# A change to a kernel

A Trainium2 kernel in raw Bass. Each change is traced through the code before it is run; then its result is given, and at the end why.

## The inputs

The reference program's inputs, by name, type and shape:

~~~text
x: float32 [8, 256, 128]
ctx_1024: float32 [8, 1601, 128]
L0_attn_W_in: float32 [128, 644]
L0_attn_W_out: float32 [256, 128]
L0_attn_dt_bias: float32 [4]
L0_attn_A_log: float32 [4]
L0_attn_D_skip: float32 [4]
L0_attn_norm_weight: float32 [256]
L0_xattn_Wq: float32 [128, 128]
L0_xattn_bq: float32 [128]
L0_xattn_Wk: float32 [128, 8]
L0_xattn_bk: float32 [8]
L0_xattn_Wv: float32 [128, 8]
L0_xattn_bv: float32 [8]
L0_xattn_Wo: float32 [128, 128]
L0_xattn_bo: float32 [128]
L0_ffn_router: float32 [128, 8]
L0_ffn_experts_gate: float32 [8, 128, 64]
L0_ffn_experts_up: float32 [8, 128, 64]
L0_ffn_experts_down: float32 [8, 64, 128]
L0_ffn_shared_gate: float32 [128, 128]
L0_ffn_shared_up: float32 [128, 128]
L0_ffn_shared_down: float32 [128, 128]
~~~

## The kernel

This version passes the check below. Parts that the changes do not touch are left out, as marked.

~~~python
from contextlib import ExitStack
import numpy as np
import concourse.bass as bass
from concourse import mybir
B, L, D = 8, 256, 128
P = 128
CH = L // P
NT = B * CH
NH, HD, NS = 4, 64, 64
DI = NH * HD
PAIRS = 16
XH, DK = 16, 8
S = 1601
KT = -(-S // P)
SP = KT * P
TAIL = S - (KT - 1) * P
NE, ED, SD = 8, 64, 128
HT = (NE * ED + SD) // P
EPS = 1e-5
PARTS = 3
QK = PARTS * PARTS * DK
# ... lines 22 to 26 left out
SPANS = 4
SPAN = -(-S // SPANS)
# ... lines 29 to 34 left out
CST_IDENT, CST_GT, CST_LE, CST_FREQ, CST_RANK, CST_SEL, CST_W = 0, 128, 256, 384, 400, 408, 408 + 4 * 128
# ... lines 36 to 51 left out
class Steps:
    def __init__(self, eng, sem, index=0, per=0, settle=None):
        self.eng, self.sem, self.base, self.per, self.k, self.settle = eng, sem, index * per, per, 0, settle
    def __call__(self, ins):
        self.k += 1
        ins.then_inc(self.sem, 1)
        self.eng.wait_ge(self.sem, self.base + self.k)
        if self.settle:
            self.settle(self.eng)
    def end(self):
# ... lines 62 to 73 stand in the diff
          ("up_made", 2), ("up_used", 2), ("down_made", 0), ("out_made", 0))
TOP_SHIFT = 3
EB = 2
FINAL = 2
POOL_STEPS, MIX_STEPS, SQUARE_STEPS, MAX_STEPS = 8, 5, 1, 4
N_SMALL = 21
LN_STEPS, MID_E, MID_U, MID_DT, MID_CUM, K_STEPS = 5, 2, 3, 11, 15, 4
def layer_norm_sums(step, X, XC, SQ, st):
    ALU, AX = mybir.AluOpType, mybir.AxisListType
    v = step.eng
    step(v.reduce_sum(st[:, 0, :], X, axis=AX.X))
    step(v.tensor_scalar(st[:, 0, :], st[:, 0, :], -1.0 / D, None, ALU.mult))
    step(v.tensor_tensor(XC, X, bc(st[:, 0, :], 2, D), ALU.add))
    step(v.tensor_tensor(SQ, XC, XC, ALU.mult))
    step(v.reduce_sum(st[:, 1, :], SQ, axis=AX.X))
def bc(ap, axis, n):
    v = ap.unsqueeze(axis)
    shape = list(v.shape)
    shape[axis] = n
    return v.to_broadcast(shape)
def build(nc, x, ctx_1024, W_in, W_out, dt_bias, A_log, D_skip, norm_weight, Wq, bq, Wk, bk, Wv, bv, Wo, bo,
# ... lines 95 to 97 left out
    ds = bass.ds
    es = ExitStack()
    with es:
        def sb(name, shape, dt=f32):
            return es.enter_context(nc.sbuf_tensor(name, shape, dt))
        def sem(name):
            return es.enter_context(nc.semaphore(name))
        X = sb("X", [P, NT, D])
        Z = sb("Z", [P, NT, DI])
        XS = sb("XS", [P, NT, DI])
        BCD = sb("BCD", [P, NT, 2 * NS + NH])
        COS = sb("COS", [P, NT, NH, PAIRS])
        SIN = sb("SIN", [P, NT, NH, PAIRS])
        KSall = sb("KSall", [P, B, SP], bf16)
        Vall = sb("Vall", [P, B, KT, 32])
        ONall = sb("ONall", [P, NT, D])
        CST = sb("CST", [P, CST_W])
        identb = sb("identb", [P, P], bf16)
        selb = sb("selb", [PARTS * NE, HT - 1, P], bf16)
        bigb = sb("bigb", [P, NH, P], bf16)
        Win = sb("Win", [P, 2 * DI + 2 * NS + NH])
        Wout = sb("Wout", [P, 2, D])
# ... lines 120 to 122 left out
        WqS = sb("WqS", [P, D])
        bqS = sb("bqS", [P, 1])
        WkvS = sb("WkvS", [P, 32])
        bkvS = sb("bkvS", [P, 1])
        WoS = sb("WoS", [P, D])
        boS = sb("boS", [P, D])
# ... lines 129 to 131 left out
        WD = sb("WD", [P, HT, D])
        ident = CST[:, CST_IDENT:CST_IDENT + P]
# ... lines 134 to 137 left out
        st = sb("st", [P, 4, NT])
# ... lines 139 to 157 left out
        XC = scr([NT, D])
        SQ = scr([NT, D])
        CTX = [scr([KT, D]) for _ in range(2)]
        CTXT = scr([2048])
        xns = scr([CH, D])
        xnT = scr([CH, P])
        KVT = scr([512])
        KF = scr([16, DK])
        KR = scr([16, DK])
        KPt = [scr([16, DK], bf16) for _ in range(PARTS)]
        KST = scr([16, P], bf16)
# ... lines 169 to 210 left out
        assert taken[0] <= 2 * NT * D + B * L + 512 + PARTS * B * L // 2
        X3T = Z[:, 0:8, :].rearrange("p a b -> p (a b)")
        SG = Z[:, 8:12, :].rearrange("p a b -> p (a b)").rearrange("p (a b) -> p a b", b=512)
        Hb = XS[:, 0:10, :].rearrange("p a b -> p (a b)").rearrange("p (a b) -> p a b", b=512)
        T8 = XS[:, 10:16, :].rearrange("p a b -> p (a b)")
        LG, SH, KY, S1, S2_, PB = [T8[:, k * 128:(k + 1) * 128].rearrange("p (n e) -> p n e", e=NE) for k in range(6)]
        CP = T8[:, 768:768 + 256].bitcast(bf16).rearrange("p (n e) -> p n e", e=32)
# ... lines 218 to 220 left out
        CTs = Z[:, 12:16, :].rearrange("p a b -> p (a b)")[0:PARTS * NE, :].bitcast(bf16)
        PS = es.enter_context(nc.psum_tensor("PS", [P, 8, 512], f32))
# ... lines 223 to 248 left out
        def settle(eng):
            eng.sem_inc(S_("settled"), 1)
        q_dram = nc.dram_tensor("q_parts", (XH, PARTS, DK, B * L), bf16, kind="Internal").ap()
# ... lines 252 to 255 left out
        def bank(k):
            return PS[:, k, :]
        def bankb(k):
            return PS[:, k, :].bitcast(bf16)
        with nc.Block() as block:
            x_in, w_in, c_in, w_set = S_("x_in"), S_("w_in"), S_("c_in"), S_("w_set")
            zeroed, consts_cast = S_("zeroed"), S_("consts_cast")
            ctx_in = [S_("ctx_in0"), S_("ctx_in1")]
            ln_vec, ln_act = S_("ln_vec"), S_("ln_act")
            xn_made, xn_turned, xnT_saved = S_("xn_made"), S_("xn_turned"), S_("xnT_saved")
            projected = [S_("projected0"), S_("projected1")]
            z_saved = [S_("z_saved0"), S_("z_saved1")]
            bcd_saved = [S_("bcd_saved0"), S_("bcd_saved1")]
            ctx_turned = [S_(f"ctx_turned{q}") for q in range(4)]
            ctxT_saved = [S_(f"ctxT_saved{q}") for q in range(4)]
            kv_made, kv_saved, kv_turned, v_saved = S_("kv_made"), S_("kv_saved"), S_("kv_turned"), S_("v_saved")
            k_split, k_steps, k_stacked = S_("k_split"), S_("k_steps"), S_("k_stacked")
            ks_turned = [S_("ks_turned0"), S_("ks_turned1")]
# ... lines 274 to 279 stand in the diff
                sp.dma_start(CST[:, :], consts).then_inc(c_in, 16)
                sp.dma_start(Win[:, :], W_in).then_inc(w_in, 16)
                sp.wait_ge(zeroed, 1)
                def load_context(b, half):
                    main = ctx_1024[:, 0:(KT - 1) * P, :].rearrange("b (p j) d -> p b j d", p=P)
                    tail = ctx_1024[:, (KT - 1) * P:S, :].rearrange("b p d -> p b d")
                    sp.dma_start(CTX[half][:, 0:KT - 1, :].unsqueeze(1), main[:, ds(b, 1)]).then_inc(ctx_in[half], 16)
                    sp.dma_start(CTX[half][0:TAIL, KT - 1:KT, :], tail[:, ds(b, 1)]).then_inc(ctx_in[half], 16)
                load_context(0, 0)
                small = [(WkvS[:, 0:DK], Wk), (WkvS[:, DK:2 * DK], Wv)]
                small += [(bkvS[32 * j:32 * j + DK, :], col(bk)) for j in range(4)]
                small += [(bkvS[32 * j + DK:32 * j + 2 * DK, :], col(bv)) for j in range(4)]
# ... lines 292 to 296 left out
                for n, (to, what) in enumerate(small):
                    sp.dma_start(to, what).then_inc(w_set, 16)
                assert len(small) == N_SMALL
                load_context(1, 1)
                with sp.Fori(1, B // 2) as i:
                    for half in range(2):
                        sp.wait_ge(ctx_turned[3], 2 * i + half - 1)
                        load_context(2 * i + half, half)
                for k, (gate, up) in enumerate(((e_gate, e_up),)):
                    for to, what in ((WG, gate), (WU, up)):
                        sp.dma_start(to[:, 0:NE * ED].rearrange("p (e d) -> p e d", e=NE),
                                     what.rearrange("e h d -> h e d")).then_inc(w_set, 16)
                sp.dma_start(WG[:, NE * ED:], s_gate).then_inc(w_set, 16)
                sp.dma_start(WU[:, NE * ED:], s_up).then_inc(w_set, 16)
                sp.dma_start(WD[:, 0:HT - 1, :], e_down.rearrange("(k e) d h -> (e d) k h", e=2)).then_inc(w_set, 16)
                sp.dma_start(WD[:, HT - 1, :], s_down).then_inc(w_set, 16)
                sp.wait_ge(w_set, 16 * (N_SMALL + 6))
            @block.gpsimd
            def _(pool):
                g = Steps(pool, S_("pool_zeroes"))
                g(nc.gpsimd.memset(WkvS[:, :], 0.0))
                g(nc.gpsimd.memset(bkvS[:, :], 0.0))
                g(nc.gpsimd.memset(eps[:, :], EPS))
                for half in range(2):
                    g(nc.gpsimd.memset(CTX[half][64:P, KT - 1, :], 0.0))
                g(nc.gpsimd.memset(CTXT[:, SP:2048], 0.0))
                g(nc.gpsimd.memset(KST[:, :, :], 0.0))
                g(nc.gpsimd.memset(Vall[:, :, :, :], 0.0))
                g(nc.gpsimd.memset(KST[:, :, MROW:MROW + PARTS], 1.0))
                g(nc.gpsimd.memset(Vall[:, :, 0:KT - 1, DK:DK + 1], 1.0))
                g(nc.gpsimd.memset(Vall[0:TAIL, :, KT - 1:KT, DK:DK + 1], 1.0))
                nc.gpsimd.memset(KSall[:, :, S:SP], 0.0).then_inc(zeroed, 1)
                with pool.Fori(0, B) as b:
                    pool.wait_ge(k_split, b + 1)
                    pool.wait_ge(ks_turned[1], PRIME + b)
                    settle(pool)
                    for j in range(PARTS):
                        to = KST[:, :, 0:QK].rearrange("p t (j i d) -> p t j i d", i=PARTS, j=PARTS)[:, :, j, :, :]
                        last = nc.gpsimd.tensor_copy(to, bc(KPt[j], 2, PARTS))
                    last.then_inc(k_stacked, 1)
            @block.scalar
            def _(act):
                act.wait_ge(zeroed, 1)
                act.wait_ge(ln_vec, LN_STEPS)
# ... lines 341 to 367 stand in the diff
                m(nc.scalar.activation(hb[:, 1, :], hb[:, 1, :], ACT.Exp))
                act.wait_ge(mid_vec, MID_U)
                m(nc.scalar.activation(tm[:, 3, :], tm[:, 2, :], ACT.Ln))
                act.wait_ge(mid_vec, MID_CUM)
                m(nc.scalar.activation(EC[:, :, :], CUM[:, 1, :, :], ACT.Exp, scale=-1.0))
                for n, to in enumerate((SIN, COS)):
                    act.wait_ge(trig_arg, n + 1)
                    nc.scalar.activation(to[:, :, :, :], T2, ACT.Sin).then_inc(sin_made, 1)
                nc.scalar.activation(Z[:, :, :], Z[:, :, :], ACT.Silu).then_inc(z_gated, 1)
            @block.vector
            def _(dve):
                dve.wait_ge(c_in, 16)
                nc.vector.tensor_copy(identb[:, :], ident)
                nc.vector.tensor_copy(selb[:, :, :], CST[0:PARTS * NE, CST_SEL:CST_SEL + (HT - 1) * P]
                                      .rearrange("p (k r) -> p k r", k=HT - 1))
                nc.vector.tensor_scalar(bigb[:, :, :], bc(mask_gt, 1, NH), 30000.0, None, ALU.mult).then_inc(consts_cast, 1)
                dve.wait_ge(x_in, 16)
                v = Steps(dve, ln_vec)
# ... lines 386 to 435 stand in the diff
                dve.wait_ge(bcd_saved[0], PRIME + B)
                dve.wait_ge(bcd_saved[1], PRIME + B)
                m(nc.vector.tensor_tensor(raw, BCD[:, :, 2 * NS:], bc(hb[:, 0, :], 1, NT), ALU.add))
                m(nc.vector.scalar_tensor_tensor(tm[:, 0, :], flat, -1.0, flat, ALU.mult, ALU.min))
                assert m.k == MID_E
                dve.wait_ge(mid_act, 2)
                m(nc.vector.tensor_scalar(tm[:, 2, :], tm[:, 1, :], 1.0, None, ALU.add))
                assert m.k == MID_U
                m(nc.vector.tensor_scalar(tm[:, 4, :], tm[:, 2, :], -1.0, None, ALU.add))
                m(nc.vector.tensor_tensor(tm[:, 4, :], tm[:, 1, :], tm[:, 4, :], ALU.subtract))
                m(nc.vector.reciprocal(tm[:, 5, :], tm[:, 2, :]))
                m(nc.vector.tensor_tensor(tm[:, 4, :], tm[:, 4, :], tm[:, 5, :], ALU.mult))
# ... lines 448 to 450 left out
                m(nc.vector.tensor_tensor(DT[:, 1, :, :], raw, bc(hb[:, 1, :], 1, NT), ALU.mult))
# ... lines 452 to 456 left out
                m(nc.vector.tensor_scalar(CV[:, 0, :, 0, :], cum[:, 0, 0], -1.0, None, ALU.mult))
# ... lines 458 to 462 left out
                fr = freq.unsqueeze(1).unsqueeze(1).to_broadcast(shape)
                m(nc.vector.tensor_tensor(ANG, bc(CUM[:, 0, :, :], 3, PAIRS), fr, ALU.mult))
                for n, (turn, shift) in enumerate(((0.0, 0.0), (0.25, np.pi / 2))):
                    if n:
                        dve.wait_ge(sin_made, 1)
                    m(nc.vector.tensor_scalar(TR, ANG, float(0.5 / np.pi), turn, ALU.mult, ALU.add))
                    m(nc.vector.tensor_scalar(TR, TR, ROUND, ROUND, ALU.add, ALU.subtract))
                    m(nc.vector.scalar_tensor_tensor(T2, TR, -TWO_PI_HI, ANG, ALU.mult, ALU.add))
                    m(nc.vector.scalar_tensor_tensor(T2, TR, -TWO_PI_LO, T2, ALU.mult, ALU.add))
                    m(nc.vector.tensor_scalar(T2, T2, float(shift), PI, ALU.add, ALU.min))
                    nc.vector.tensor_scalar(T2, T2, -PI, None, ALU.max).then_inc(trig_arg, 1)
                    dve.wait_ge(trig_arg, n + 1)
                for k in range(2):
                    m(nc.vector.tensor_scalar(Wout[:, k, :], Wout[:, k, :], nw[:, k:k + 1], None, ALU.mult))
            @block.tensor
            def _(pe):
                pe.wait_ge(c_in, 16)
# ... lines 480 to 537 stand in the diff
                    last = nc.tensor.matmul(bank(0)[:, 64 * c:64 * c + 64], mask, rhs, start=True, stop=True)
                last.then_inc(cum_made, 1)
        with nc.Block() as block:
            mixer_zeroed = S_("mixer_zeroed")
            b_turned_in, b_plain, c_ready, dtx_made = S_("b_rotated"), S_("b_plain"), S_("c_ready"), S_("dtx_made")
            pool_steps, mix_steps, square_steps = S_("pool_steps"), S_("mix_steps"), S_("square_steps")
            seg_made = [S_("seg_made0"), S_("seg_made1")]
            btt_made, btt_saved, ctt_made, ctt_saved = S_("btt_made"), S_("btt_saved"), S_("ctt_made"), S_("ctt_saved")
            seg_summed = [S_("seg_summed0"), S_("seg_summed1")]
# ... lines 547 to 553 left out
            def rotate(eng, step, src, to, t1, t2, n, sem=None):
                sh = [P, CH, NH, PAIRS]
                pair = src[:, :, 0:2 * PAIRS].rearrange("p n (i two) -> p n two i", two=2)
                one, two = (pair[:, :, k, :].unsqueeze(2).to_broadcast(sh) for k in range(2))
# ... lines 558 to 561 left out
                step(eng.tensor_tensor(a, cos, one, ALU.mult))
                step(eng.tensor_tensor(c, sin, two, ALU.mult))
                step(eng.tensor_tensor(dst[:, :, :, :, 0], a, c, ALU.add))
                step(eng.tensor_tensor(a, cos, two, ALU.mult))
                step(eng.tensor_tensor(c, sin, one, ALU.mult))
                final = eng.tensor_tensor(dst[:, :, :, :, 1], a, c, ALU.subtract)
# ... lines 568 to 572 left out
            def _(pool):
                g = Steps(pool, S_("mixer_zeroes"))
# ... lines 575 to 578 left out
                def mixer(b, h):
                    p = Steps(pool, pool_steps, b, POOL_STEPS, settle)
                    n = ds(2 * b, CH)
                    Bp, Cp = BCD[:, n, PAIRS * 2:NS], BCD[:, n, NS + PAIRS * 2:2 * NS]
                    pool.wait_ge(state_made, PRIME + b - 1)
                    pool.wait_ge(btt_made, PRIME + b - 1)
                    settle(pool)
                    nc.gpsimd.tensor_copy(BT[h][:, :, :, PAIRS * 2:], bc(Bp, 2, NH)).then_inc(b_plain, 1)
                    pool.wait_ge(ctt_made, PRIME + b - 1)
                    settle(pool)
                    p(nc.gpsimd.tensor_copy(CT[h][:, :, :, PAIRS * 2:], bc(Cp, 2, NH)))
                    rotate(pool, p, BCD[:, n, NS:2 * NS], CT[h], c1, c2, n)
                    xs4 = XS[:, n, :].rearrange("p n (h e) -> p n h e", h=NH)
                    nc.gpsimd.tensor_tensor(CE[h], CT[h][:, 1, :, :], bc(EC[:, ds(2 * b + 1, 1), :].rearrange("p n h -> p (n h)"), 2, NS),
                                            ALU.mult).then_inc(c_ready, 1)
                    pool.wait_ge(y_made, PRIME + b - 1)
                    settle(pool)
                    p(nc.gpsimd.tensor_tensor(dtx[h], xs4, bc(DT[:, 0, n, :], 3, HD), ALU.mult))
                    nc.gpsimd.tensor_tensor(dtxe[h], dtx[h][:, 0], bc(EC[:, ds(2 * b, 1), :].rearrange("p n h -> p (n h)"), 2, HD),
                                            ALU.mult).then_inc(dtx_made, 1)
                    p.end()
# ... lines 600 to 603 left out
            def _(act):
                def save_btt(b, h):
                    act.wait_ge(btt_made, PRIME + b + 1)
                    act.wait_ge(products_made[1], PRIME + b - 1)
                    nc.scalar.copy(BTT[h], bank(B_TURN).rearrange("p (a t) -> p a t", t=P)).then_inc(btt_saved, 1)
                def save_ctt(b, h):
# ... lines 610 to 614 left out
                    nc.scalar.copy(z[64:P, :, :, 1, :], v[64:P]).then_inc(ctt_saved, 1)
# ... lines 616 to 637 left out
                def save_yt(b):
                    act.wait_ge(yt_made, PRIME + b + 1)
                    act.wait_ge(mix_out, PRIME + b)
                    nc.scalar.copy(YT, bank(B_TURN).rearrange("p (a t) -> p a t", t=P)).then_inc(yt_saved, 1)
# ... lines 642 to 644 left out
                def body(b, h, last=False):
                    save_state(b)
                    if not last:
                        ahead(b + 1, 1 - h)
                        for c in range(CH):
                            make_decays(b + 1, 1 - h, c)
                    square_y(b)
                    save_yt(b)
# ... lines 653 to 662 left out
            def _(dve):
# ... lines 664 to 672 left out
                def make_seg(b, c):
# ... lines 674 to 676 left out
                    nc.vector.tensor_tensor(SR[c], bc(mask_le, 1, NH), bc(adt, 2, P), ALU.mult).then_inc(seg_made[c], 1)
# ... lines 678 to 682 left out
                def gate_y(b):
# ... lines 684 to 694 left out
                    nc.vector.tensor_tensor(Y, Y, Z[:, n, :], ALU.mult).then_inc(y_gated, 1)
                def keep_raw(b):
# ... lines 697 to 701 left out
                    nc.vector.tensor_copy(XC[:, n, :], bank(C_TURN)[:, 0:L].rearrange("p (c d) -> p c d", c=CH)).then_inc(raw_saved, 1)
                def body(b, h, last=False):
                    if not last:
                        rotate_b(b + 1, 1 - h)
                    for c in range(CH):
                        mix(b, h, c)
                    if not last:
                        for c in range(CH):
                            make_seg(b + 1, c)
                    gate_y(b)
                    keep_raw(b)
# ... lines 713 to 722 left out
            def _(pe):
# ... lines 724 to 795 left out
                def body(b, h, last=False):
                    for c in range(CH):
                        products(b, h, c)
                    state(b, h)
                    if not last:
                        turn_b(b + 1, 1 - h)
                        turn_c(b + 1, 1 - h)
                    outputs(b, h)
                    if not last:
                        for c in range(CH):
                            sum_seg(b + 1, c)
                    turn_y(b, last)
                    project_y(b, last)
# ... lines 809 to 819 left out
        with nc.Block() as block:
# ... lines 821 to 840 left out
            def _(act):
# ... lines 842 to 848 left out
                for r in blocks:
                    act.wait_ge(normed_turned, r + 1)
                    nc.scalar.copy(xqT[:, r * TB:(r + 1) * TB], bank(r)).then_inc(normed_saved, 1)
            @block.vector
            def _(dve):
# ... lines 854 to 859 left out
                for r in blocks:
                    n = slice(4 * r, 4 * r + 4)
                    nc.vector.tensor_tensor(XC[:, n, :], XC[:, n, :], bc(st[:, 3, n], 2, D), ALU.mult).then_inc(normed, 1)
                m = Steps(dve, q_steps)
                for r in blocks:
# ... lines 865 to 870 left out
                    nc.vector.tensor_tensor(QP[:, 2, tok], QF, QP[:, 1, tok], ALU.subtract).then_inc(q_parts_made, 1)
# ... lines 872 to 882 left out
        with nc.Block() as block:
            q_stacked = [[S_(f"q_stacked{2 * par + g}") for g in range(2)] for par in range(2)]
            keys_max, keys_exp, values_ready = S_("keys_max"), S_("keys_exp"), S_("values_ready")
            unit_made = [S_(f"unit_made{k}") for k in range(SPANS)]
            unit_taken = [S_(f"unit_taken{k}") for k in range(SPANS)]
            max_steps, max_split, max_turned, max_saved, max_stacked = (
# ... lines 889 to 906 left out
            def _(sp):
                def stack_queries(b, g, par, b_before=None):
                    if b_before is not None:
                        sp.wait_ge(scored[1], PRIME + score_fill(b_before, g, KT, 1))
                    src = q_dram[g * GH:(g + 1) * GH, :, :, ds(L * b, L)].rearrange("h i d t -> (i d) h t")
                    for j in range(PARTS):
                        r = j * PARTS * DK
                        sp.dma_start(Qg[par][g][r:r + PARTS * DK, :].rearrange("p (h t) -> p h t", h=GH), src)\
                            .then_inc(q_stacked[par][g], 16)
# ... lines 916 to 919 left out
                def body(b, par, last=False, queries=True):
                    stack_maxima(b, 1, par)
                    if queries:
                        stack_queries(b + 2, 0, par, b)
                    if not last:
                        stack_maxima(b + 1, 0, 1 - par)
                    if queries:
                        stack_queries(b + 2, 1, par, b)
# ... lines 928 to 938 left out
            def _(act):
                def save_maxima(b, g):
                    act.wait_ge(max_turned, PRIME + 2 * b + g + 1)
                    act.wait_ge(max_stacked, PRIME + 16 * (2 * b + g))
                    nc.scalar.copy(MT[0:PARTS * NQ, :], bankb(AUX)[0:PARTS * NQ, 0:P]).then_inc(max_saved, 1)
# ... lines 944 to 949 left out
                def body(b, last=False):
                    for g in range(2):
                        for kt in range(KT):
                            exponentials(b, g, kt)
                            if kt == KT - FINAL and not (last and g):
                                save_maxima(*following(b, g))
# ... lines 956 to 960 left out
            def _(dve):
                def take_max(b, g, u):
                    qt, k = u // SPANS, u % SPANS
                    dve.wait_ge(unit_made[k], PRIME + (2 * b + g) * NQ + qt + 1)
                    nc.vector.tensor_reduce(NMX[:, k, qt:qt + 1], bank(UNIT + k)[:, 0:SPAN], axis=AX.X, op=ALU.max, negate=True)\
                        .then_inc(unit_taken[k], 1)
                def split_maxima(b, g):
                    m = Steps(dve, max_steps, 2 * b + g, MAX_STEPS)
                    for k in range(SPANS):
                        dve.wait_ge(unit_taken[k], PRIME + (2 * b + g + 1) * NQ)
                    dve.wait_ge(max_turned, PRIME + 2 * b + g)
# ... lines 972 to 976 left out
                    nc.vector.tensor_tensor(MP[:, 2, :], NR, MP[:, 1, :], ALU.subtract).then_inc(max_split, 1)
                    dve.wait_ge(max_split, PRIME + 2 * b + g + 1)
                def save_sums(b, g):
                    dve.wait_ge(summed[parity(g, KT - 1)], PRIME + sum_count(b, g, KT - 1) + 1)
# ... lines 981 to 993 left out
                def body(b, first=False, last=False):
                    for g in range(2):
                        for kt in range(KT):
                            todo = () if last and g else units(kt)
                            for k, u in enumerate(todo):
                                take_max(*following(b, g), u)
                                if k == 1 and kt == 0 and (g or not first):
                                    save_sums(*((b, 0) if g else (b - 1, 1)))
                            if last and g and kt == 0:
                                save_sums(b, 0)
                            if kt == 1 and (g or not first):
                                finish(*((b, 0) if g else (b - 1, 1)))
                        if not (last and g):
                            split_maxima(*following(b, g))
# ... lines 1008 to 1017 left out
            def _(pool):
                def keys_for_max(b):
                    for k in range(SPANS):
                        pool.wait_ge(unit_taken[k], PRIME + 2 * b * NQ)
                    settle(pool)
                    nc.gpsimd.tensor_copy(KSa[0:MROW, :], KSall[0:MROW, ds(b, 1), :].rearrange("p b s -> p (b s)"))\
                        .then_inc(keys_max, 1)
                def keys_for_exp(b, par):
                    pool.wait_ge(scored[1], PRIME + score_fill(b - 1, 0, 0, 0))
                    settle(pool)
                    nc.gpsimd.tensor_copy(KSb[par], KSall[:, ds(b, 1), :].rearrange("p b s -> p (b s)")).then_inc(keys_exp, 1)
                def values(b, par):
                    for r in range(2):
                        pool.wait_ge(summed[r], PRIME + KT * (b - 1))
                    settle(pool)
                    nc.gpsimd.tensor_copy(Vc[par], Vall[:, ds(b, 1), :, :].rearrange("p b k e -> p (b k) e")).then_inc(values_ready, 1)
# ... lines 1034 to 1037 left out
                nc.gpsimd.tensor_copy(KSb[0], KSall[:, 0, :]).then_inc(keys_exp, 1)
                nc.gpsimd.tensor_copy(Vc[0], Vall[:, 0, :, :]).then_inc(values_ready, 1)
# ... lines 1040 to 1044 left out
            def _(pe):
                def fill_unit(b, g, par, turn, u):
                    qt, k = u // SPANS, u % SPANS
                    pe.wait_ge(unit_taken[k], PRIME + (2 * b + g) * NQ + qt)
                    if u == 0:
                        pe.wait_ge(q_stacked[par][g], PRIME + 16 * PARTS * (turn + 1))
                        if g == 0:
                            pe.wait_ge(keys_max, PRIME + b)
                    at = min(k * SPAN, S - SPAN)
                    nc.tensor.matmul(bank(UNIT + k)[:, 0:SPAN], Qg[par][g][:, qt * P:(qt + 1) * P], KSa[:, at:at + SPAN],
                                     start=True, stop=True).then_inc(unit_made[k], 1)
                def turn_maxima(b, g):
                    pe.wait_ge(heads_out, PRIME + 2 * b + g - 1)
                    pe.wait_ge(max_split, PRIME + 2 * b + g + 1)
                    settle(pe)
                    nc.tensor.transpose(bankb(AUX)[0:PARTS * NQ, 0:P], MP.rearrange("p i q -> p (i q)"), identb[:, :])\
                        .then_inc(max_turned, 1)
                def score(b, g, par, kt, j):
                    pe.wait_ge(powered[j % 2], PRIME + score_fill(b, g, kt, j))
                    if kt == 0 and j == 0:
                        pe.wait_ge(max_stacked, PRIME + 16 * (2 * b + g + 1))
                        if g == 0:
                            pe.wait_ge(keys_exp, PRIME + b + 1)
                    nc.tensor.matmul(bank(RING + j % 2), KSb[par][:, kt * P:(kt + 1) * P], Qg[par][g][:, j * 512:(j + 1) * 512],
                                     start=True, stop=True).then_inc(scored[j % 2], 1)
                def weigh(b, g, par, kt):
                    for r in range(2):
                        pe.wait_ge(powered[r], PRIME + score_fill(b, g, kt, 2) + 1)
                    if kt == 0:
                        pe.wait_ge(sums_saved, PRIME + 2 * b + g)
                        if g == 0:
                            pe.wait_ge(values_ready, PRIME + b + 1)
# ... lines 1077 to 1086 left out
                def body(b, par, turn, first=False, last=False):
                    for g in range(2):
                        more = not (g == 1 and last)
                        after = following(b, g)
                        after_par, after_turn = (par, turn) if g == 0 else (1 - par, turn + par)
                        for kt in range(KT):
                            todo = list(units(kt)) if more else []
                            def maxima(first, n):
                                for u in todo[first:first + n]:
                                    fill_unit(*after, after_par, after_turn, u)
                            maxima(0, 1)
                            score(b, g, par, kt, 0)
                            maxima(1, 2)
                            score(b, g, par, kt, 1)
                            if kt:
                                weigh(b, g, par, kt - 1)
                            elif g:
                                weigh(b, 0, par, KT - 1)
                            elif not first:
                                weigh(b - 1, 1, 1 - par, KT - 1)
                            score(b, g, par, kt, 2)
                            maxima(3, 2)
                            score(b, g, par, kt, 3)
                            maxima(5, len(todo))
                            if kt == 1 and (g or not first):
                                finish(*((b, 0) if g else (b - 1, 1)))
                            if kt == KT - FINAL and more:
                                turn_maxima(*after)
# ... lines 1115 to 1128 left out
        with nc.Block() as block:
# ... lines 1130 to 1143 left out
            def _(sp):
                o = out.rearrange("b (c p) d -> p (b c) d", p=P)
                with sp.Fori(0, NT * P // TB) as q:
                    sp.wait_ge(out_made, PRIME + q + 1)
                    sp.dma_start(o[:, ds(4 * q, 4), :], X[:, ds(4 * q, 4), :]).then_inc(stored, 16)
                sp.wait_ge(stored, 16 * (NT * P // TB))
            @block.scalar
            def _(act):
                for r in blocks:
                    act.wait_ge(on_turned, r + 1)
                    nc.scalar.copy(X3T[:, r * TB:(r + 1) * TB], bank(r)).then_inc(onT_saved, 1)
# ... lines 1155 to 1158 left out
                for r in blocks:
                    act.wait_ge(x3_turned, r + 1)
                    nc.scalar.copy(X3T[:, r * TB:(r + 1) * TB], bank(r)).then_inc(x3_saved, 1)
# ... lines 1162 to 1164 left out
                nc.scalar.copy(CTs[:, :].rearrange("p (k t) -> p k t", k=2),
                               PS[0:PARTS * NE, 4:6, :].bitcast(bf16)).then_inc(coef_saved, 1)
# ... lines 1167 to 1172 left out
            def _(dve):
                nc.vector.tensor_tensor(X[:, :, :], X[:, :, :], bc(boS[:, :], 1, NT), ALU.add).then_inc(bias_added, 1)
# ... lines 1175 to 1184 left out
                for r in blocks:
                    n = slice(4 * r, 4 * r + 4)
                    nc.vector.tensor_tensor(XC[:, n, :], XC[:, n, :], bc(st[:, 3, n], 2, D), ALU.mult).then_inc(xn3_made, 1)
# ... lines 1188 to 1207 left out
                part = [CP[:, :, i * NE:(i + 1) * NE] for i in range(PARTS)]
# ... lines 1209 to 1211 left out
                nc.vector.tensor_tensor(part[2], CR, part[1], ALU.subtract).then_inc(coef_split, 1)
                with dve.Fori(0, NT * P // TB) as q:
                    dve.wait_ge(down_made, PRIME + q)
                    for k in range(HT):
# ... lines 1216 to 1218 left out
                        if k < HT - 1:
# ... lines 1220 to 1222 left out
                            nc.vector.tensor_tensor(Hb[:, k, :], Hb[:, k, :], bank(4 + par), ALU.mult).then_inc(up_used[par], 1)
                        else:
                            nc.vector.tensor_tensor(Hb[:, k, :], SG[:, par, :], bank(2 + par), ALU.mult).then_inc(up_used[par], 1)
# ... lines 1226 to 1298 left out
~~~

## The check

Each version is built for the chip and then run in the instruction-level simulator with its race detector on. The run must end, and the outputs must be finite and agree with the reference within bounds. A version can fail by a data race, a semaphore race, a deadlock, NaN or inf, wrong values, a read of memory that it has not written, or a refusal by the build. The simulator fills memory that was never written with NaN and refuses most reads of bytes that still belong to an earlier tile. The race detector takes semaphore waits and drains, with what follows from them, as order. Queue order serves between TensorE's matmuls and transposes, except in the row-tile case below; on another engine it does not order a compute instruction's write after an earlier compute instruction's read, whatever the distance. It also counts as data races, when nothing orders them, two engines on one PSUM bank and 32-partition quadrant, reads included; two matmuls from different row tiles of one tiling mode into one bank and quadrant; and two Pool instructions in which different Q7 cores both read or both write the same 16 partitions, the cores being counted from each operand's start partition. A wait on an engine's compute instruction covers its earlier compute instructions. Most reads of SBUF or PSUM bytes last written under another tensor's name are refused, padding included.

## Change 1, to the kernel above

~~~diff
--- before.py
+++ after.py
@@ -62,12 +62,13 @@
         assert self.k == self.per, (self.sem, self.k, self.per)
 PRIME = 2
 PRIMED = (("projected", 2), ("z_saved", 2), ("bcd_saved", 2), ("xnT_saved", 0), ("xn_turned", 0), ("ctxT_saved", 4),
-          ("kv_made", 0), ("kv_turned", 0), ("k_stacked", 0), ("ks_turned", 2), ("ks_saved", 2),
+          ("kv_made", 0), ("kv_turned", 0), ("v_saved", 0), ("k_stacked", 0), ("ks_turned", 2), ("ks_saved", 2),
           ("b_rotated", 0), ("b_plain", 0), ("c_ready", 0), ("dtx_made", 0), ("seg_made", 2), ("btt_made", 0),
           ("btt_saved", 0), ("ctt_made", 0), ("ctt_saved", 0), ("seg_summed", 2), ("decays_made", 2),
           ("products_made", 2), ("mixed", 2), ("state_made", 0), ("state_saved", 0), ("y_made", 0), ("y_read", 0),
           ("y_gated", 0), ("yt_made", 0), ("yt_saved", 0), ("mix_out", 0), ("raw_saved", 0), ("squared", 0),
-          ("q_stacked", 4), ("keys_max", 0), ("keys_exp", 0), ("values_ready", 0), ("unit_made", SPANS), ("unit_taken", SPANS), ("max_split", 0), ("max_turned", 0),
+          ("q_stacked", 4), ("keys_max", 0), ("keys_exp", 0), ("values_ready", 0),
+          ("unit_made", SPANS), ("unit_taken", SPANS), ("max_split", 0), ("max_turned", 0),
           ("max_saved", 0), ("max_stacked", 0), ("scored", 2), ("powered", 2), ("summed", 2), ("sums_saved", 0),
           ("sums_turned", 0), ("heads_out", 0),
           ("gate_made", 2), ("gate_used", 2),
@@ -274,6 +275,7 @@
             ks_saved = [S_("ks_saved0"), S_("ks_saved1")]
             mid_vec, mid_act, cum_made = S_("mid_vec"), S_("mid_act"), S_("cum_made")
             trig_arg, sin_made, z_gated = S_("trig_arg"), S_("sin_made"), S_("z_gated")
+            XN, ZX, BC, STACK, CTXB, KV = 0, (1, 2), (3, 3), 4, (5, 6), 7
             @block.sync
             def _(sp):
                 sp.dma_start(X[:, :, :], x.rearrange("b (c p) d -> p (b c) d", p=P)).then_inc(x_in, 16)
@@ -341,27 +343,31 @@
                 a = Steps(act, ln_act)
                 a(nc.scalar.activation(st[:, 2, :], st[:, 1, :], ACT.Ln, bias=eps[:, :], scale=1.0 / D))
                 a(nc.scalar.activation(st[:, 3, :], st[:, 2, :], ACT.Exp, scale=-0.5))
-                with act.Fori(0, B // 2) as i:
-                    for half in range(2):
-                        b = 2 * i + half
-                        act.wait_ge(xn_turned, PRIME + b + 1)
-                        act.wait_ge(projected[1], PRIME + b)
-                        nc.scalar.copy(xnT[:, :, :], bank(0)[:, 0:CH * P].rearrange("p (c t) -> p c t", c=CH))\
-                            .then_inc(xnT_saved, 1)
-                        for c in range(CH):
-                            act.wait_ge(projected[c], PRIME + b + 1)
-                            settle(act)
-                            n = ds(2 * b + c, 1)
-                            nc.scalar.copy(Z[:, n, :], bank(1 + 2 * c)[:, 0:DI].unsqueeze(1))
-                            nc.scalar.copy(XS[:, n, :], bank(1 + 2 * c)[:, DI:2 * DI].unsqueeze(1)).then_inc(z_saved[c], 1)
-                        if half == 0:
-                            act.wait_ge(w_set, 16 * N_SMALL)
-                        act.wait_ge(kv_made, PRIME + b + 1)
-                        act.wait_ge(kv_turned, PRIME + b)
-                        nc.scalar.activation(KVT[:, :], bank(7), ACT.Identity, bias=bkvS[:, :]).then_inc(kv_saved, 1)
-                        act.wait_ge(ks_turned[0], PRIME + b + 1)
+                def keep_stack(b):
+                    act.wait_ge(ks_turned[0], PRIME + b + 1)
+                    settle(act)
+                    nc.scalar.copy(KSall[:, ds(b, 1), 0:8 * P], bankb(STACK).unsqueeze(1)).then_inc(ks_saved[0], 1)
+                def body(b, first=False):
+                    act.wait_ge(xn_turned, PRIME + b + 1)
+                    act.wait_ge(projected[1], PRIME + b)
+                    nc.scalar.copy(xnT[:, :, :], bank(XN)[:, 0:CH * P].rearrange("p (c t) -> p c t", c=CH)).then_inc(xnT_saved, 1)
+                    for c in range(CH):
+                        act.wait_ge(projected[c], PRIME + b + 1)
                         settle(act)
-                        nc.scalar.copy(KSall[:, ds(b, 1), 0:8 * P], bankb(7).unsqueeze(1)).then_inc(ks_saved[0], 1)
+                        n = ds(2 * b + c, 1)
+                        nc.scalar.copy(Z[:, n, :], bank(ZX[c])[:, 0:DI].unsqueeze(1))
+                        nc.scalar.copy(XS[:, n, :], bank(ZX[c])[:, DI:2 * DI].unsqueeze(1)).then_inc(z_saved[c], 1)
+                    if first:
+                        act.wait_ge(w_set, 16 * N_SMALL)
+                    else:
+                        keep_stack(b - 1)
+                    act.wait_ge(kv_made, PRIME + b + 1)
+                    act.wait_ge(kv_turned, PRIME + b)
+                    nc.scalar.activation(KVT[:, :], bank(KV), ACT.Identity, bias=bkvS[:, :]).then_inc(kv_saved, 1)
+                body(0, first=True)
+                with act.Fori(1, B) as b:
+                    body(b)
+                keep_stack(B - 1)
                 m = Steps(act, mid_act)
                 act.wait_ge(mid_vec, MID_E)
                 m(nc.scalar.activation(tm[:, 1, :], tm[:, 0, :], ACT.Exp))
@@ -386,50 +392,60 @@
                 layer_norm_sums(v, X[:, :, :], XC, SQ, st)
                 assert v.k == LN_STEPS
                 dve.wait_ge(ln_act, 2)
-                with dve.Fori(0, B // 2) as i:
-                    for half in range(2):
-                        b = 2 * i + half
-                        dve.wait_ge(xn_turned, PRIME + b)
-                        n = ds(2 * b, CH)
-                        nc.vector.tensor_tensor(xns[:, :, :], XC[:, n, :], bc(st[:, 3, n], 2, D), ALU.mult).then_inc(xn_made, 1)
-                        def keep_ctxT(q, n):
-                            dve.wait_ge(ctx_turned[q], b + 1)
-                            dve.wait_ge(kv_made, PRIME + b)
-                            nc.vector.tensor_copy(CTXT[:, 512 * q:512 * q + n], bank(5 + q % 2)[:, 0:n]).then_inc(ctxT_saved[q], 1)
-                        def keep_bcd(c):
-                            dve.wait_ge(projected[c], PRIME + b + 1)
-                            settle(dve)
-                            nc.vector.tensor_copy(BCD[:, ds(2 * b + c, 1), :], bank(2 + 2 * c)[:, 0:2 * NS + NH].unsqueeze(1))\
-                                .then_inc(bcd_saved[c], 1)
-                        keep_ctxT(0, 512)
-                        keep_ctxT(1, 512)
-                        keep_bcd(0)
-                        keep_ctxT(2, 512)
-                        keep_ctxT(3, P)
-                        keep_bcd(1)
-                        k = Steps(dve, k_steps, b, K_STEPS)
-                        dve.wait_ge(kv_turned, PRIME + b + 1)
-                        if half == 0:
-                            dve.wait_ge(zeroed, 1)
-                        kv = bank(7).rearrange("p (s j e) -> p j s e", s=4, j=4)
-                        settle(dve)
-                        k(nc.vector.tensor_copy(KF.rearrange("p (j s) d -> p j s d", j=4), kv[:, :, :, 0:DK]))
-                        settle(dve)
-                        for j in range(3):
-                            nc.vector.tensor_copy(Vall[:, ds(b, 1), 4 * j:4 * j + 4, 0:DK], kv[:, j:j + 1, :, DK:2 * DK])
-                        nc.vector.tensor_copy(Vall[0:TAIL, ds(b, 1), KT - 1:KT, 0:DK], kv[0:TAIL, 3:4, 0:1, DK:2 * DK])\
-                            .then_inc(v_saved, 1)
-                        dve.wait_ge(k_stacked, PRIME + b)
-                        k(nc.vector.tensor_copy(KPt[0], KF))
-                        k(nc.vector.tensor_tensor(KR, KF, KPt[0], ALU.subtract))
-                        k(nc.vector.tensor_copy(KPt[1], KR))
-                        k.end()
-                        nc.vector.tensor_tensor(KPt[2], KR, KPt[1], ALU.subtract).then_inc(k_split, 1)
-                        dve.wait_ge(k_split, b + 1)
-                        dve.wait_ge(ks_turned[1], PRIME + b + 1)
-                        settle(dve)
-                        nc.vector.tensor_copy(KSall[:, ds(b, 1), 8 * P:S], bankb(7)[:, 0:S - 8 * P].unsqueeze(1))\
-                            .then_inc(ks_saved[1], 1)
+                def make_xn(b):
+                    dve.wait_ge(xn_turned, PRIME + b)
+                    n = ds(2 * b, CH)
+                    nc.vector.tensor_tensor(xns[:, :, :], XC[:, n, :], bc(st[:, 3, n], 2, D), ALU.mult).then_inc(xn_made, 1)
+                def keep_ctxT(b, q, n):
+                    dve.wait_ge(ctx_turned[q], b + 1)
+                    dve.wait_ge(kv_made, PRIME + b)
+                    nc.vector.tensor_copy(CTXT[:, 512 * q:512 * q + n], bank(CTXB[q % 2])[:, 0:n]).then_inc(ctxT_saved[q], 1)
+                def keep_bcd(b, c):
+                    dve.wait_ge(projected[c], PRIME + b + 1)
+                    settle(dve)
+                    nc.vector.tensor_copy(BCD[:, ds(2 * b + c, 1), :], bank(BC[c])[:, 0:2 * NS + NH].unsqueeze(1))\
+                        .then_inc(bcd_saved[c], 1)
+                def keep_stack(b):
+                    dve.wait_ge(ks_turned[1], PRIME + b + 1)
+                    settle(dve)
+                    nc.vector.tensor_copy(KSall[:, ds(b, 1), 8 * P:S], bankb(STACK)[:, 0:S - 8 * P].unsqueeze(1))\
+                        .then_inc(ks_saved[1], 1)
+                def body(b, first=False, last=False):
+                    keep_ctxT(b, 0, 512)
+                    keep_ctxT(b, 1, 512)
+                    keep_bcd(b, 0)
+                    keep_ctxT(b, 2, 512)
+                    keep_ctxT(b, 3, P)
+                    keep_bcd(b, 1)
+                    if not first:
+                        keep_stack(b - 1)
+                    if not last:
+                        make_xn(b + 1)
+                    k = Steps(dve, k_steps, b, K_STEPS)
+                    dve.wait_ge(kv_turned, PRIME + b + 1)
+                    if first:
+                        dve.wait_ge(zeroed, 1)
+                    kv = bank(KV).rearrange("p (s j e) -> p j s e", s=4, j=4)
+                    settle(dve)
+                    k(nc.vector.tensor_copy(KF.rearrange("p (j s) d -> p j s d", j=4), kv[:, :, :, 0:DK]))
+                    settle(dve)
+                    for j in range(3):
+                        nc.vector.tensor_copy(Vall[:, ds(b, 1), 4 * j:4 * j + 4, 0:DK], kv[:, j:j + 1, :, DK:2 * DK])
+                    nc.vector.tensor_copy(Vall[0:TAIL, ds(b, 1), KT - 1:KT, 0:DK], kv[0:TAIL, 3:4, 0:1, DK:2 * DK])\
+                        .then_inc(v_saved, 1)
+                    dve.wait_ge(k_stacked, PRIME + b)
+                    k(nc.vector.tensor_copy(KPt[0], KF))
+                    k(nc.vector.tensor_tensor(KR, KF, KPt[0], ALU.subtract))
+                    k(nc.vector.tensor_copy(KPt[1], KR))
+                    k.end()
+                    nc.vector.tensor_tensor(KPt[2], KR, KPt[1], ALU.subtract).then_inc(k_split, 1)
+                    dve.wait_ge(k_split, b + 1)
+                make_xn(0)
+                body(0, first=True)
+                with dve.Fori(1, B - 1) as b:
+                    body(b)
+                body(B - 1, last=True)
+                keep_stack(B - 1)
                 m = Steps(dve, mid_vec)
                 raw = DT[:, 0, :, :]
                 flat = raw.rearrange("p n h -> p (n h)")
@@ -480,58 +496,67 @@
                 pe.wait_ge(w_in, 16)
                 pe.wait_ge(consts_cast, 1)
                 pe.wait_ge(zeroed, 1)
-                with pe.Fori(0, B // 2) as i:
-                    for half in range(2):
-                        b = 2 * i + half
-                        def turn_ctx(q, n):
-                            if q < 2:
-                                pe.wait_ge(ctxT_saved[q + 2], PRIME + b)
-                            else:
-                                pe.wait_ge(ctxT_saved[q - 2], PRIME + b + 1)
-                            for t in range(n):
-                                last = nc.tensor.transpose(bank(5 + q % 2)[:, t * P:(t + 1) * P], CTX[half][:, 4 * q + t, :], ident)
-                            last.then_inc(ctx_turned[q], 1)
-                        def project(c):
-                            pe.wait_ge(xnT_saved, PRIME + b + 1)
-                            pe.wait_ge(z_saved[c], PRIME + b)
-                            pe.wait_ge(bcd_saved[c], PRIME + b)
-                            nc.tensor.matmul(bank(1 + 2 * c), xnT[:, c, :], Win[:, 0:2 * DI], start=True, stop=True)
-                            nc.tensor.matmul(bank(2 + 2 * c)[:, 0:2 * NS + NH], xnT[:, c, :], Win[:, 2 * DI:],
-                                             start=True, stop=True).then_inc(projected[c], 1)
-                        pe.wait_ge(xn_made, b + 1)
-                        pe.wait_ge(xnT_saved, PRIME + b)
-                        for c in range(CH):
-                            last = nc.tensor.transpose(bank(0)[:, c * P:(c + 1) * P], xns[:, c, :], ident)
-                        last.then_inc(xn_turned, 1)
-                        pe.wait_ge(ctx_in[half], 32 * (i + 1))
-                        turn_ctx(0, 4)
-                        turn_ctx(1, 4)
-                        project(0)
-                        turn_ctx(2, 4)
-                        turn_ctx(3, 1)
-                        project(1)
-                        if half == 0:
-                            pe.wait_ge(w_set, 16 * N_SMALL)
-                        for q in range(4):
-                            pe.wait_ge(ctxT_saved[q], PRIME + b + 1)
+                def turn_ctx(b, half, q, n):
+                    if q < 2:
+                        pe.wait_ge(ctxT_saved[q + 2], PRIME + b)
+                    else:
+                        pe.wait_ge(ctxT_saved[q - 2], PRIME + b + 1)
+                    for t in range(n):
+                        last = nc.tensor.transpose(bank(CTXB[q % 2])[:, t * P:(t + 1) * P], CTX[half][:, 4 * q + t, :], ident)
+                    last.then_inc(ctx_turned[q], 1)
+                def project(b, c):
+                    pe.wait_ge(xnT_saved, PRIME + b + 1)
+                    pe.wait_ge(z_saved[c], PRIME + b)
+                    pe.wait_ge(bcd_saved[c], PRIME + b)
+                    nc.tensor.matmul(bank(ZX[c]), xnT[:, c, :], Win[:, 0:2 * DI], start=True, stop=True)
+                    nc.tensor.matmul(bank(BC[c])[:, 0:2 * NS + NH], xnT[:, c, :], Win[:, 2 * DI:], start=True, stop=True)\
+                        .then_inc(projected[c], 1)
+                def turn_stack(b, part):
+                    if part == 0:
+                        pe.wait_ge(k_stacked, PRIME + b + 1)
                         pe.wait_ge(ks_saved[1], PRIME + b)
-                        for j in range(4):
-                            last = nc.tensor.matmul(PS[32 * j:32 * j + 32, 7, :], WkvS[:, :], CTXT[:, 512 * j:512 * j + 512],
-                                                    start=True, stop=True)
-                        last.then_inc(kv_made, 1)
-                        pe.wait_ge(kv_saved, b + 1)
-                        for t in range(4):
-                            last = nc.tensor.transpose(bank(7)[:, t * P:(t + 1) * P], KVT[:, t * P:(t + 1) * P], ident)
-                        last.then_inc(kv_turned, 1)
-                        pe.wait_ge(k_stacked, PRIME + b + 1)
-                        pe.wait_ge(v_saved, b + 1)
-                        for t in range(8):
-                            last = nc.tensor.transpose(bankb(7)[:, t * P:(t + 1) * P], KST[:, t, :], identb[:, :])
-                        last.then_inc(ks_turned[0], 1)
+                    else:
                         pe.wait_ge(ks_saved[0], PRIME + b + 1)
-                        for t in range(8, KT):
-                            last = nc.tensor.transpose(bankb(7)[:, (t - 8) * P:(t - 7) * P], KST[:, t, :], identb[:, :])
-                        last.then_inc(ks_turned[1], 1)
+                    for t in (range(8), range(8, KT))[part]:
+                        last = nc.tensor.transpose(bankb(STACK)[:, (t % 8) * P:(t % 8 + 1) * P], KST[:, t, :], identb[:, :])
+                    last.then_inc(ks_turned[part], 1)
+                def body(b, half, turn, first=False):
+                    pe.wait_ge(xn_made, b + 1)
+                    pe.wait_ge(xnT_saved, PRIME + b)
+                    for c in range(CH):
+                        last = nc.tensor.transpose(bank(XN)[:, c * P:(c + 1) * P], xns[:, c, :], ident)
+                    last.then_inc(xn_turned, 1)
+                    pe.wait_ge(ctx_in[half], 32 * (turn + 1))
+                    turn_ctx(b, half, 0, 4)
+                    turn_ctx(b, half, 1, 4)
+                    project(b, 0)
+                    turn_ctx(b, half, 2, 4)
+                    turn_ctx(b, half, 3, 1)
+                    project(b, 1)
+                    if not first:
+                        turn_stack(b - 1, 0)
+                    if first:
+                        pe.wait_ge(w_set, 16 * N_SMALL)
+                    for q in range(4):
+                        pe.wait_ge(ctxT_saved[q], PRIME + b + 1)
+                    pe.wait_ge(v_saved, PRIME + b)
+                    for j in range(4):
+                        last = nc.tensor.matmul(PS[32 * j:32 * j + 32, KV, :], WkvS[:, :], CTXT[:, 512 * j:512 * j + 512],
+                                                start=True, stop=True)
+                    last.then_inc(kv_made, 1)
+                    if not first:
+                        turn_stack(b - 1, 1)
+                    pe.wait_ge(kv_saved, b + 1)
+                    for t in range(4):
+                        last = nc.tensor.transpose(bank(KV)[:, t * P:(t + 1) * P], KVT[:, t * P:(t + 1) * P], ident)
+                    last.then_inc(kv_turned, 1)
+                body(0, 0, 0, first=True)
+                with pe.Fori(0, B // 2 - 1) as i:
+                    for k in range(2):
+                        body(2 * i + 1 + k, 1 - k, i + k)
+                body(B - 1, 1, B // 2 - 1)
+                for part in range(2):
+                    turn_stack(B - 1, part)
                 pe.wait_ge(mid_vec, MID_DT)
                 for c, mask in enumerate((mask_gt, mask_le)):
                     rhs = DT[:, :, :, :].rearrange("p k (b c) h -> p k b c h", c=2)[:, :, :, c, :]
~~~

### Trace

1. Hunks in order.
 - PRIMED: `("v_saved", 0)` is added, so `v_saved` is one primed semaphore; the `keys_max` line is only split.
 - Names: `XN, ZX, BC, STACK, CTXB, KV = 0, (1, 2), (3, 3), 4, (5, 6), 7` assigns PSUM banks.
 - Scalar: Z/XS are read from banks 1 and 2 (was 1 and 3). The copy of `KSall` columns 0:1024 moves to bank 4 and one trip later. The loop is peeled: body 0, trips 1 to 7, then a last `keep_stack`.
 - Vector: BCD is read from bank 3 for both c (was 2 and 4). `make_xn` runs one trip ahead, `keep_stack` one trip behind. Body 0 and body 7 are peeled.
 - Tensor: the same bank changes, `turn_stack` split in two parts and delayed a trip, a new wait `pe.wait_ge(v_saved, PRIME + b)`, and a loop of three trips of two bodies.

2. PRIMED and `v_saved`. The old wait was `v_saved, b + 1` after the same trip's transposes; the new one is `PRIME + b` before the kv matmuls. With priming to 2, trip 0 passes at 2, trip 4 needs 6 (four saves), trip 7 needs 9 (seven saves). One increment comes per Vector body, on the last Vall copy, and the KF copy from bank 7 precedes it. So the kv matmuls of trip b follow all Vector reads of bank 7 in trip b-1. The body of the priming code is left out; the table's count 0 is used by other single semaphores such as `kv_made`.

3. Trip indices on Tensor. `body(2 * i + 1 + k, 1 - k, i + k)`: i=0 gives (1, half 1, turn 0) and (2, half 0, turn 1); i=1 gives (3, 1, 1) and (4, 0, 2); i=2 gives (5, 1, 2) and (6, 0, 3). Then `body(7, 1, 3)`. The wait `ctx_in[half], 32 * (turn + 1)` asks 64 at b=2 and 128 at b=7, and each load adds 32. Block 2 is the second load of half 0 and block 7 the fourth of half 1, so the counts agree.

4. Does the delayed stack deadlock? Tensor trip b: `turn_stack(b - 1, 0)` waits `k_stacked` at PRIME+b. Pool's trip b-1 gives that after `k_split` reaches b, at the end of Vector's body b-1. Vector needs there only `kv_turned` PRIME+b, given at the end of Tensor's body b-1. Next, the kv matmuls need ctxT saves of trip b, which Vector makes before its `keep_stack(b - 1)`. Then `turn_stack(b - 1, 1)` needs `ks_saved[0]` PRIME+b from Scalar's `keep_stack(b - 1)`, which comes before Scalar waits `kv_made`. Vector's `keep_stack(b - 1)` then passes, and `kv_saved` follows. No cycle for b=1, 4 or 7; after the loops `turn_stack(7, 0)` needs `k_stacked` 10, which Pool's eighth trip gives.

5. Bank 4. Part 0 of trip b waits `ks_saved[1]` PRIME+b, after Vector's read of part 1 of trip b-1; part 1 waits `ks_saved[0]` PRIME+b+1, after Scalar's read of part 0. Both readers wait `ks_turned[part]`. Eight transposes of 128 bf16 columns fill 2 KiB, one bank. KST is rewritten by Pool only after `ks_turned[1]` PRIME+b. Nothing open there.

6. `make_xn(b + 1)` ahead. It waits `xn_turned` PRIME+b+1, the transposes that read xns in trip b, and Tensor's trip b+1 waits `xn_made` b+2. Closed by `dve.wait_ge(xn_turned, PRIME + b)` read with its argument.

7. Banks 1 and 2. `project(b, c)` writes `ZX[c]` after `z_saved[c]` PRIME+b, and Scalar reads after `projected[c]` PRIME+b+1. Each c has its own bank and semaphore, so these hold.

8. Bank 3: both `BC[0]` and `BC[1]` are 3, so `bank(BC[c])[:, 0:2 * NS + NH]` is columns 0:132 for either c, on all 128 partitions. Two hand-overs must be ordered.
 First, `project(b, 0)` against Vector's read in `keep_bcd(b - 1, 1)`. It waits `bcd_saved[0]` PRIME+b, the wrong c, but the body begins with `pe.wait_ge(xn_made, b + 1)`, and `make_xn(b)` follows `keep_bcd(b - 1, 1)` on Vector. A wait on an engine's compute instruction covers its earlier compute instructions, so this one is ordered.
 Second, `project(b, 1)` against Vector's read in `keep_bcd(b, 0)`. What does Tensor wait for between `project(b, 0)` and `project(b, 1)`?

9. Trip 0 by hand. Tensor: `project(0, 0)` writes bank 3 and raises `projected[0]` to 3. `turn_ctx(0, 0, 2, 4)` waits `ctxT_saved[0]` at 3; `turn_ctx(0, 0, 3, 1)` waits `ctxT_saved[1]` at 3. `project(0, 1)` waits `xnT_saved` 3 (already met), `z_saved[1]` 2 (primed) and `bcd_saved[1]` 2 (primed). Then `nc.tensor.matmul(bank(BC[c])...)` writes bank 3 again.
 Vector: `keep_ctxT(0, 0, 512)`, `keep_ctxT(0, 1, 512)`, then `keep_bcd(0, 0)`, which raises `bcd_saved[0]` to 3. The latest Vector instruction that Tensor has waited for is `keep_ctxT(0, 1, 512)`, which is before the bank 3 read. `keep_ctxT(b, 2, ...)` comes after it, but its `ctxT_saved[2]` is waited for only at the kv matmuls, after `project(b, 1)`.
 Could Scalar carry the order? `z_saved[1]` PRIME+b is the previous trip's, and Scalar waits for no `bcd_saved`. So it does not.

10. Middle and last trips. At b=4, `project(4, 1)` waits `bcd_saved[1]` at 6, the save of trip 3, and `ctxT_saved[1]` at 7, before `keep_bcd(4, 0)`. At b=7 the same with 9 and 10. Before the change c=0 read bank 2 and c=1 bank 4, so no such wait was needed. The read and the later write touch the same 132 columns; the Trainium skill's PSUM page says that Tensor writing and Vector reading one bank and quadrant at once raises a collision, and that banks must be guarded with semaphores.

11. Remaining places. The closing matmuls into bank 0 wait `mid_vec` MID_DT; Scalar's last bank 0 read is covered by `xnT_saved`, waited in `project`. `CTXB` keeps banks 5 and 6 with the same `ctxT_saved` waits. KVT is rewritten after `kv_turned` PRIME+b.

12. Weighing. The stack, kv and xn pipelines are ordered and no cycle was found. The one fault is bank 3: `project(b, 1)` overwrites it with no wait that follows `keep_bcd(b, 0)`, in every trip. It rests on missing order, so a detector that works from waits should report it from the first trip; wrong BCD values would only be a consequence on some schedules. The forecast is a data race on PSUM.

Verdict before the run: it fails with a data race (chance of passing: 4 in 100).

### Result

The version failed with a data race.

~~~text
PsumBankConflict: PSUM bank conflict (core 0): DVE READ(PS) and the earlier PE WRITE(PS) both use PSUM bank 3, partitions 0-31, and nothing orders them: the earlier instruction is PE instruction #19 and engine DVE is only synchronized with PE instructions through #12.
Prior Instruction I-705 :  PE Matmult out=[dt.float32@PS_set+1536:[[4096, 128], [1, 132]]] in=[dt.float32@Win_set+512:[[644, 128], [1, 132]], dt.float32@SCR_set+9856:[[18200, 128], [1, 128]]] start_tensor_calc=True stop_tensor_calc=True tile_size=(128, 128) tile_position=(0, 0)  update:S[projected1]++1
Current Instruction I-401 : DVE TensorCopy out=[dt.float32@BCD_set:[[2112, 128], [1, 132]]] in=[dt.float32@PS_set+1536:[[4096, 128], [1, 132]]]  update:S[bcd_saved0]++1
~~~

## Trying a fix

Steps 8 and 9 found it: PE #19 is the bank 3 matmul of `project(0, 1)`, updating `projected1`. The DVE read updates `bcd_saved0` and is synchronized only through #12, the end of `project(0, 0)`. The repair must make each `project` wait for the preceding bank 3 read.

~~~diff
--- before.py
+++ after.py
@@ -508,5 +508,5 @@
                     pe.wait_ge(xnT_saved, PRIME + b + 1)
                     pe.wait_ge(z_saved[c], PRIME + b)
-                    pe.wait_ge(bcd_saved[c], PRIME + b)
+                    pe.wait_ge(bcd_saved[1 - c], PRIME + b + c)
                     nc.tensor.matmul(bank(ZX[c]), xnT[:, c, :], Win[:, 0:2 * DI], start=True, stop=True)
                     nc.tensor.matmul(bank(BC[c])[:, 0:2 * NS + NH], xnT[:, c, :], Win[:, 2 * DI:], start=True, stop=True)\
~~~

For c=1 the wait asks `bcd_saved[0]` at PRIME+b+1, this trip's `keep_bcd(b, 0)`; for c=0 it asks `bcd_saved[1]` at PRIME+b, the previous trip's last read. Vector order covers the older reads. `keep_bcd(b, 0)` needs only `projected[0]` and two context saves whose sources precede `project(b, 1)`, so no cycle appears. The main risk is a second fault in the delayed stack, hidden by this early report; recounting its waits found none. Chance of passing: 92 in 100.

The patched version passed the check.

The run confirms that the fault is gone; the patched version was not run on a chip. The patch cures it and keeps the shared bank. "must make each `project` wait" is too wide: `project(b, 0)` was already ordered through `xn_made`. "needs only" omits Vector's queue order: `keep_bcd(b, 0)` also follows `make_xn(b)`, already awaited by Tensor, and for b above 0 the rest of `body(b - 1)`, whose waits ask `kv_turned` at PRIME+b and `k_stacked` at PRIME+b-1. The context saves wait `kv_made` at PRIME+b. Tensor's part in all of these stands in trips before b, so no cycle follows. Given up: overlapping `project(b, 1)` with that read.

## Why change 1 failed

The deciding rule, that two engines on one PSUM bank and quadrant need an order, stands in the message and the Trainium skill's PSUM page. Before the change, banks 2 and 4 kept the two halves apart, so each half's own `bcd_saved` count was enough. A chip is open to harm too: a late Vector read takes the second half's values for the first, and an overlapping one is a collision.

The trace in hindsight. The forecast was right. Step 9 decided it, naming the very pair of the message; steps 8 and 10 frame it correctly.

Step 4 has false words: "Vector needs there only `kv_turned` PRIME+b". Before `k_split`, `body(b - 1)` also meets `dve.wait_ge(k_stacked, PRIME + b)` with argument b-1, so it needs `k_stacked` at PRIME+b-1 as well. That comes from Pool's trip b-2, or at b=1 from the priming, so no cycle follows.

Step 2 rested on the left-out priming code and said so. The patched version keeps the `v_saved` priming and the delayed stack, and its run settles that together they neither hang nor race in the simulator.

To carry over. When a software-pipelining change maps two uses onto one PSUM bank and quadrant, check that each write is ordered after the read of the use just before it there. That use's own semaphore, one that a later compute instruction of the reader raises, or a chain of waits through another engine that starts from one of these will serve; a wait for the same index's read one trip earlier is not enough by itself.
